# A change to a kernel

A Trainium2 kernel in raw Bass. Each change is traced through the code before it is run; then its result is given, and at the end why.

## The inputs

From the reference program:

~~~python
kernel_name = 'mk_xattn_seq_d2_seqx_r4_0f86f0'
~~~

The reference program's inputs, by name, type and shape:

~~~text
x: float32 [4, 512, 512]
ctx_2048: float32 [4, 64, 512]
mask_BxS2_bf1: bool [4, 64]
mask_BxS2_ik0: int32 [4, 64]
L0_xattn_ln1_w: float32 [512]
L0_xattn_ln1_b: float32 [512]
L0_xattn_q_w: float32 [512, 512]
L0_xattn_q_b: float32 [512]
L0_xattn_k_w: float32 [512, 512]
L0_xattn_k_b: float32 [512]
L0_xattn_v_w: float32 [512, 512]
L0_xattn_v_b: float32 [512]
L0_xattn_cproj_w: float32 [512, 512]
L0_xattn_cproj_b: float32 [512]
L0_xattn_ln2_w: float32 [512]
L0_xattn_ln2_b: float32 [512]
L0_xattn_fc_w: float32 [512, 2048]
L0_xattn_fc_b: float32 [2048]
L0_xattn_proj_w: float32 [2048, 512]
L0_xattn_proj_b: float32 [512]
L1_xattn_q_w: float32 [512, 512]
L1_xattn_q_b: float32 [512]
L1_xattn_kv_w: float32 [512, 1024]
L1_xattn_kv_b: float32 [1024]
L1_xattn_out_w: float32 [512, 512]
L1_xattn_out_b: float32 [512]
L1_xattn_postnorm_w: float32 [512]
L1_xattn_mlp_w1: float32 [512, 2048]
L1_xattn_mlp_b1: float32 [2048]
L1_xattn_mlp_w2: float32 [2048, 512]
L1_xattn_mlp_b2: float32 [512]
~~~

## The kernel

This version passes the check below. Parts that the changes do not touch are left out, as marked.

~~~python
from contextlib import ExitStack
import concourse.bass as bass
from concourse import mybir
F32 = mybir.dt.float32
F32R = mybir.dt.float32r
U8 = mybir.dt.uint8
I32 = mybir.dt.int32
ACT = mybir.ActivationFunctionType
ALU = mybir.AluOpType
AX_X = mybir.AxisListType.X
ds = bass.ds
P = 128
B, S, D = 4, 512, 512
C = 64
H, HD = 16, 32
INNER = 4 * D
KT = D // P
TT = S // P
# ... lines 19 to 24 left out
PRING = 5
NGRP = INNER // D
NCH = D // P
FC1_BANK = (0, 1, 2, 0)
HALF = TT // 2
PAIRS = HG // 2
ONE = 1
class Layer:
    def __init__(self, index, mlp_units, att_units):
        self.index = index
        self.units = att_units
        self.before = mlp_units
# ... lines 37 to 39 left out
NSTEP = len(STEPS)
# ... lines 41 to 48 left out
def fillers(c, last):
    if c < 2:
        names = (f"Q{c + 2}", f"K{c + 2}", f"KC{c + 2}")
    else:
        names = () if last else (f"nQ{c - 2}", f"nK{c - 2}", f"nKC{c - 2}")
    turns = c == 1 and not last
# ... lines 55 to 61 stand in the diff
    for c in range(G):
        turn = [(TURN + 0.5, 1, f"R{c + 1}")] if c + 1 < G else [] if last else [(TURN + 0.5, 1, "nR0")]
# ... lines 64 to 75 stand in the diff
    n = (lambda *us: []) if last else (lambda *us: [f"n{u}" for u in us])
    out = ["Q2", "V"] + p(0) + ["Q3"]
# ... lines 78 to 86 left out
def use0(u, kind=None):
    return FIRST0.index(u) if kind is None else BEGIN0[kind] + UNITS0[kind].index(u)
def since(b, per, n):
# ... lines 90 to 101 stand in the diff
    j, t = STEPS[i % NSTEP]
    return t in (1, 3) or (t == TT and j % 2 == 0)
# ... lines 104 to 109 left out
STACK = 16 * 13
def stack_count(c):
# ... lines 112 to 118 stand in the diff
            return es.enter_context(nc.sbuf_tensor(name, shape, dt))
        started = []
        def sem(name):
            started.append(es.enter_context(nc.semaphore(name)))
            return started[-1]
        bank = [es.enter_context(nc.psum_tensor(f"bank{i}", [P, 512], F32)) for i in range(8)]
        W = sb("W", [P, 4, 2, KT, D], F32R)
        raw = sb("raw", [P, 2, D], F32)
        ident = sb("ident", [P, P], F32)
# ... lines 128 to 141 left out
        FA = sb("FA", [P, max(NF_ATT, NF_MLP)], F32)
        def cut(arena, sizes):
            o, parts = 0, []
# ... lines 145 to 149 left out
        nT = rows_[0:H, 0:2 * P].rearrange("p (s n) -> p s n", s=2)
# ... lines 151 to 156 left out
        xT = xT_.rearrange("p (h k n) -> p h k n", h=2, k=KT)
# ... lines 158 to 164 left out
        tok_, ct_, pf_, sg_, oa_, nm_, qt_, kt_ = cut(FA, [
            TT * D, D, PRING * S, 2 * S, KT * S, 4 * 16, 2 * S, 2 * NK])
        qt = qt_.bitcast(F32R).rearrange("p (h n) -> p h n", h=2)
        kt = kt_.bitcast(F32R).rearrange("p (h n) -> p h n", h=2)
        pf = pf_.rearrange("p (r n) -> p r n", r=PRING)
# ... lines 170 to 175 stand in the diff
        nm_main, nm_ctx, nm = nm_[:, 0:16], nm_[:, 16:32], nm_[:, 32:48]
        xT0_, cT0_, qg_, KB_, VB_, kk_, KM_, first_, PT_, aT_ = cut(RA, [
            2 * KT * S, 2 * KT * P, 2 * 2 * S, 2 * G * HG * C, 2 * G * PAIRS * P, 2 * G * C,
            B * HG * C, P, 2 * PAIRS * 2 * S, 2 * KT * S])
# ... lines 180 to 197 left out
        yT_, g_, *ahead_ = cut(RA, [2 * KT * B * S, 2 * 4 * S] + 3 * [HALF * D])
        yT = yT_.rearrange("p (b h k n) -> p b h k n", b=B, h=2, k=KT)
        gs = g_.rearrange("p (h r n) -> p h r n", h=2, r=4)
        acc_, nt_ = cut(FA, [B * TT * D, TT * D])
        nt_ = nt_.rearrange("p (r t n) -> p r t n", r=2, t=HALF)
        nt, gf = nt_[:, 0, :, :], nt_[:, 1, :, :]
# ... lines 204 to 209 stand in the diff
        par_loaded = sem("par_loaded")
# ... lines 211 to 214 left out
        x_loaded = sem("x_loaded")
        c_loaded = sem("c_loaded")
# ... lines 217 to 219 left out
        pb_full = sem("pb_full")
        pb_free = sem("pb_free")
        act_out = sem("act_out")
# ... lines 223 to 241 left out
        xres_loaded = sem("xres_loaded")
# ... lines 243 to 248 stand in the diff
        w0_loaded = [sem(f"w0_loaded{i}") for i in range(4)]
# ... lines 250 to 267 left out
        acc_added = sem("acc_added")
# ... lines 269 to 283 left out
        def tokens(t):
            return t.rearrange("b (t p) d -> p b t d", p=P)
# ... lines 286 to 321 left out
        def wait_apart(eng, *waits):
            for sem_, v in waits:
                eng.wait_ge(sem_, v)
            eng.sem_inc(passed, 1)
        block = es.enter_context(nc.Block())
        @block.sync
        def _(sp):
            def inputs0(nb):
                sp.dma_start(tok0, tokens(x)[:, ds(nb, 1), :, :]).then_inc(tok_loaded, 16)
# ... lines 331 to 339 left out
            sp.dma_start(mask2, mask_int.rearrange("(o b) c -> o (b c)", o=1)).then_inc(mask_loaded, 16)
# ... lines 341 to 360 left out
            def attention0():
                src, dst = tokens(x), tokens(x1)
                def residual(b, t):
                    sp.dma_start(res0[:, t:t + 1, :], src[:, ds(b, 1), t:t + 1, :]).then_inc(res_loaded, 16)
                def store(b, t):
                    sp.dma_start(dst[:, ds(b, 1), t:t + 1, :], res0[:, t:t + 1, :]).then_inc(stored, 16)
                def batch(b, kind):
                    if kind != REAR:
                        wait_apart(sp, (pb0_full, since(b, USES0, BEGIN0[kind] - 2)))
                        inputs0(b + 1)
                    for t in range(TT):
                        if kind != FRONT:
                            sp.wait_ge(pb0_free, since(b, USES0, use0(f"pO{t}", kind) + 1))
                            store(b - 1, t)
                            wait_apart(sp, (stored, since(b, 64, 16 * (t + 1) - 64)))
                        residual(b, t)
                        if kind == REAR and t == 0:
                            wait_apart(sp, (w0_qo, 2 * KT + ONE))
                            for q in range(4):
                                tokens_ahead(LAYERS[0], q)
                    if kind == REAR:
                        for t in range(TT):
                            sp.wait_ge(pb0_free, since(b, USES0, use0(f"O{t}", kind) + 1))
                            store(b, t)
# ... lines 385 to 387 left out
                with sp.Fori(1, B - 1) as b:
# ... lines 389 to 395 stand in the diff
                def parts(x, nb, c):
                    for half in range(2):
                        wait_apart(sp, (stacked[c % 2][half], at(0, nb, STACK, stack_count(c - 2) if c >= 2 else 0)))
                    sp.dma_start((q_parts, k_parts)[x][c % 2], (qt, kt)[x].bitcast(F32)).then_inc(parted[x][c % 2], 16)
                def stack(nb, c, half, xs=(0, 1)):
                    to = stacked[c % 2][half]
                    heads = slice(2 * half, 2 * half + 2)
                    for x in xs:
                        dst_, src_, order_ = ((QS, q_parts, (0, 0, 1)), (KS, k_parts, (0, 1, 0)))[x]
                        wait_apart(sp, (parted[x][c % 2], at(0, nb, 32, 16 * (c // 2 + 1))))
                        rows_of = src_[c % 2].rearrange("(j p) h n -> p j h n", p=HD)
                        for r, part in enumerate(order_):
                            sp.dma_start(dst_[r * HD:(r + 1) * HD, c % 2, heads, :].bitcast(F32),
                                         rows_of[:, heads, part, :]).then_inc(to, 16)
# ... lines 410 to 413 left out
                def max_row(nb, c):
                    sp.dma_start(QS[ROWMAX:ROWMAX + 1, c % 2, :, :].rearrange("o j (q n) -> o (j q) n", n=P).bitcast(F32),
                                 nT[:, c % 2, :].bitcast(F32)).then_inc(maxed[c % 2], 16)
                def residual(b):
                    sp.dma_start(tok, src[:, ds(b, 1), :, :]).then_inc(xres_loaded, 16)
                def batch(b, last):
# ... lines 420 to 432 left out
                    for c in range(G):
# ... lines 434 to 440 left out
                        if last and c == G - 1:
                            wait_apart(sp, (pb_full, at(0, b, USES, use1(f"R{G - 1}", last) + 1)),
                                       (parted[0][1], at(0, b, 32, 32)), (parted[1][1], at(0, b, 32, 32)))
                            for q in range(2):
                                tokens_ahead(LAYERS[1], q)
# ... lines 446 to 452 stand in the diff
                            parts(0, nb, nc_)
                        sums(HG * c)
                        if ahead:
                            pair(0, (0,))
                            wait_apart(sp, (pb_free, at(0, b, USES, use1(f"{pre}KC{nc_}", last) + 1)))
                            parts(1, nb, nc_)
                        sums(HG * c + 1)
                        if not (last and c == G - 1):
                            u = f"R{c + 1}" if c + 1 < G else "nR0"
                            wait_apart(sp, (pb_free, at(0, b, USES, use1(u, last) + 1)))
# ... lines 463 to 474 left out
                    for t in range(TT):
                        wait_apart(sp, (pb_free, at(0, b, USES, use1(f"O{t}", last) + 1)))
                        sp.dma_start(dst[:, ds(b, 1), t:t + 1, :], tok[:, t:t + 1, :]).then_inc(stored1, 16)
                for b in range(B):
                    sp.wait_ge(layer_stored[b], 16 + ONE)
                sp.dma_start(brow[:, :], w["out_b"].partition_broadcast(P)).then_inc(brow_loaded, 16)
                sp.wait_ge(rows_set, 16 * 8 + ONE)
                for c in range(2):
                    sp.wait_ge(pb_free, use1(f"nQ{c}", first=True) + 1 + ONE)
                    parts(0, 0, c)
# ... lines 485 to 487 left out
                    sp.wait_ge(pb_free, use1(f"nKC{c}", first=True) + 1 + ONE)
# ... lines 489 to 494 stand in the diff
                    batch(b, False)
                batch(B - 1, True)
            def first_inputs1():
# ... lines 498 to 503 stand in the diff
                    for rows_of, n, src in ((QS[ROWMASK:ROWMASK + 1, slot, :, :], S, ones),
                                            (KS[ROWMASK:ROWMASK + 1, slot, :, 0:S], S, zeros),
                                            (KS[ROWMAX:ROWMAX + 1, slot, :, 0:S], S, ones),
                                            (KS[ROWMAX:ROWMAX + 1, slot, :, S:NK], C, ones)):
                        sp.dma_start(rows_of.bitcast(F32), src[:, 0:n].unsqueeze(1).to_broadcast([1, HG, n]))\
                            .then_inc(rows_set, 16)
            def mlp(L):
                if L.index == 0:
# ... lines 512 to 531 left out
                else:
# ... lines 533 to 538 left out
                    onto(1)
                    onto(2)
                    sp.wait_ge(normed, applied(L, 4) + ONE)
                    tokens_ahead(L, 7)
# ... lines 543 to 548 stand in the diff
                    sp.dma_start(dst[:, b, :, :],
                                 acc_[:, b * TT * D:(b + 1) * TT * D].rearrange("p (t d) -> p t d", d=D))\
                        .then_inc(layer_stored[b], 16)
# ... lines 552 to 555 left out
            for b in range(B):
                sp.wait_ge(layer_stored[b], 32 + ONE)
        @block.gpsimd
        def _(pool):
            pool.sem_inc(ident_ready, ONE)
            pool.memset(ident[:], 0.0).then_inc(ident_ready, 1)
# ... lines 562 to 620 left out
            def mlp_group_weights(L, g):
# ... lines 622 to 627 left out
                elif g == 0:
                    pool.wait_ge(pb_full, at(0, B - 1, USES, use1("KC3", True) + 1))
                elif g == 1 and L.index == 0:
                    pool.wait_ge(pb0_full, since(B - 1, USES0, use0("O3", REAR) + 1))
                elif g == 1:
                    pool.wait_ge(pb_full, at(0, B - 1, USES, use1("O3", True) + 1))
                else:
                    pool.wait_ge(a_full, base(L, NGRP * TT) + (g - 1) * B * TT + ONE)
# ... lines 636 to 669 left out
                def batch(b, kind, more=()):
                    if kind != FRONT:
                        residual(b, 1)
                    for c in range(1, G):
                        if c == G - 1 and kind != REAR:
                            spread(b + 1, b)
                        probs(b, c)
                        if kind == FRONT and c == 1:
                            weights_lo(1)
                        for _ in range(2):
                            next(more, None) if more else None
                    if kind != REAR:
                        probs(b + 1, 0)
                    else:
                        residual(b, 0)
# ... lines 685 to 695 left out
            def attention1():
                def batch(b, last):
                    more = mlp_group_weights(LAYERS[1], 0) if last else None
                    for n in range(BSTEP):
                        m, r = C if STEPS[n % NSTEP][1] == TT else P, n % PRING
                        if lo_by_pool(n):
                            wait_apart(pool, (p_exp, at(0, b, BSTEP, n + 1)))
                            pool.tensor_tensor(pl[0:m, r, :], pf[0:m, r, :], ph[0:m, r, :].bitcast(F32),
                                               ALU.subtract).then_inc(p_lo_pool, 1)
                        elif not hi_by_act(n):
                            wait_apart(pool, (p_exp, at(0, b, BSTEP, n + 1)), (pv_step, at(0, b, BSTEP, n - PRING + 1)))
                            pool.tensor_scalar(ph[0:m, r, :], pf[0:m, r, :], 1.0, 0.0,
                                               ALU.mult, ALU.add).then_inc(p_hi, 1)
                        if last and n >= 2 * NSTEP and n % 5 == 0:
                            next(more, None)
                        t, at_t = divmod(n - 3 * NSTEP, TT + 1)
                        if t >= 0 and at_t == 2:
                            wait_apart(pool, (xres_loaded, at(0, b, 16, 16)))
                            pool.tensor_tensor(tok[:, t, :], tok[:, t, :], brow[:, :], ALU.add).then_inc(xres_biased, 1)
                    if last:
                        for _ in more:
                            pass
# ... lines 718 to 733 left out
        def _(act):
# ... lines 735 to 752 left out
            def attention0():
# ... lines 754 to 798 left out
                def p_hi_(b, c):
                    act.wait_ge(o0_full, since(b, G, c - 1))
                    for a in range(PAIRS):
                        act.wait_ge(pt_full, since(b, 2 * G, 2 * c + a + 1))
                        act.activation(PT[:, c % 2, a, 0, :], bank[4 + a][:, :], ACT.Copy).then_inc(pt_hi, 1)
# ... lines 804 to 807 left out
                def batch(b, kind):
                    ahead = kind != REAR
                    if kind != FRONT:
                        o_hi_(b, G - 1, 1)
                    exp(b, 1)
                    q_hi(b, "Q2", kind, b)
                    p_hi_(b, 0)
                    if ahead:
                        sqrt(b + 1)
                        act.activation(cols[:, NPAR + 3:NPAR + 4], cols[:, NPAR:NPAR + 1], ACT.Exp)
                    values(b, kind)
                    q_hi(b, "Q3", kind, b)
                    p_hi_(b, 1)
                    if ahead:
                        context(b, kind)
                    exp(b, 2)
                    if ahead:
                        turned(b + 1, b, 0, kind)
                        turned(b + 1, b, 1, kind)
                        keys_hi(b + 1, b, kind)
                        turned(b + 1, b, 2, kind)
                    p_hi_(b, 2)
                    exp(b, 3)
                    if ahead:
                        turned(b + 1, b, 3, kind)
                    else:
                        sqrt_mlp(LAYERS[0], 0)
                    if kind != FRONT:
                        act.wait_ge(pb0_full, since(b, USES0, use0("pO3", kind) + 1))
                    o_hi_(b, 0)
                    o_hi_(b, 1)
                    if ahead:
                        q_hi(b, "nQ0", kind, b + 1)
                        exp(b + 1, 0)
                    else:
                        turned_mlp(LAYERS[0], 0, 0, 2)
                        turned_mlp(LAYERS[0], 0, 1, 3)
                    p_hi_(b, 3)
                    o_hi_(b, 2)
                    if ahead:
                        q_hi(b, "nQ1", kind, b + 1)
                    else:
                        o_hi_(b, 3)
                        turned_mlp(LAYERS[0], 0, 2, 2)
                        turned_mlp(LAYERS[0], 0, 3, 3)
                def weights_hi(i):
                    act.wait_ge(w0_loaded[i], 16 + ONE)
                    for k in range(KT):
                        act.activation(W[:, (1, 2, 0, 3)[i], 0, k, :], first_w[i][:, k, :], ACT.Copy).then_inc(w0_hi, 1)
# ... lines 857 to 872 left out
                batch(0, FRONT)
# ... lines 874 to 879 stand in the diff
                    act.wait_ge(pb_full, at(0, b, USES, n + 1))
                    return bank[n % 2]
                def hi(b, u, last=False, first=False):
                    kind = u.lstrip("n")
                    if kind[0] in "QK":
                        c = int(kind[-1])
                        own = b + 1 if u[0] == "n" and not first else b
# ... lines 887 to 896 stand in the diff
                        if not first:
# ... lines 898 to 900 left out
                    elif kind[0] == "Q":
                        act.activation(qt[:, 0, :], src[:, :], ACT.Identity, bias=par("q_b1", int(kind[1:])))\
                            .then_inc(act_out, 1)
                        return
                    else:
                        o, n = (S, C) if kind[1] == "C" else (0, S)
                        act.activation(kt[:, 0, o:o + n], src[:, 0:n], ACT.Identity, bias=par("k_b1", int(kind[-1])))\
                            .then_inc(act_out, 1)
                        return
                    act.activation(dst, src, ACT.Copy).then_inc(act_out, 1)
                def batch(b, last):
                    def exp(n):
# ... lines 913 to 927 left out
                        act.activation(pf[0:m, r, :], src, ACT.Exp, scale=SCALE1).then_inc(p_exp, 1)
# ... lines 929 to 933 left out
                    for c in range(G):
                        at_step = {s0 + n: u for s0, n, u in fillers(c, last)}
# ... lines 936 to 947 left out
                    def as_hi_(k):
                        if k == 0:
                            wait_apart(act, (pv_step, at(0, b, BSTEP, BSTEP)))
                        wait_apart(act, (pb_free, at(0, b, USES, use1(f"B{k}", last) + 1)))
# ... lines 952 to 964 left out
                    else:
# ... lines 966 to 971 left out
                        for u in range(2, 4):
# ... lines 973 to 979 stand in the diff
            def mlp(L):
                b1 = col["fc_b" if L.index == 0 else "mlp_b1"]
                def batch(b, g, ahead):
                    def gelu(i):
                        n = base(L, NGRP * NCH) + g * B * NCH + i
# ... lines 985 to 995 stand in the diff
                    gelu(3)
                    if ahead:
                        turned_mlp(L, b + 1, 2)
                        turned_mlp(L, b + 1, 3)
# ... lines 1000 to 1007 stand in the diff
            attention1()
            mlp(LAYERS[1])
        @block.vector
        def _(dve):
# ... lines 1012 to 1036 left out
            def norm_stats(L, nb):
                before = applied(L, 2 * nb - 1) if nb else 4 * B * L.index
                for h in range(2):
                    q = 2 * nb + h
                    dve.wait_ge(nt_loaded[q % 4], 16 * (2 * L.index + q // 4 + 1) + ONE)
# ... lines 1042 to 1075 left out
            def split_lo(dst, src, hi, sem_):
                dve.tensor_tensor(dst, src, hi.bitcast(F32), ALU.subtract).then_inc(sem_, 1)
# ... lines 1078 to 1102 left out
            def attention0():
# ... lines 1104 to 1256 left out
                batch(0, FRONT)
# ... lines 1258 to 1272 stand in the diff
                        t = int(kind[1:])
                        m = C if t == TT else P
                        split_lo(VP[0:m, t, :, HD:2 * HD], src[0:m, :].rearrange("p (h d) -> p h d", h=H),
                                 VP[0:m, t, :, 0:HD], pb_free)
                    elif kind[0] == "Q":
                        dve.scalar_tensor_tensor(out=qt[:, 1, :], in0=src[:, :], scalar=par("q_b1", int(kind[1:])),
                                                 in1=qt[:, 0, :].bitcast(F32), op0=ALU.add,
                                                 op1=ALU.subtract).then_inc(pb_free, 1)
                    else:
                        o, n = (S, C) if kind[1] == "C" else (0, S)
                        dve.scalar_tensor_tensor(out=kt[:, 1, o:o + n], in0=src[:, 0:n], scalar=par("k_b1", int(kind[-1])),
                                                 in1=kt[:, 0, o:o + n].bitcast(F32), op0=ALU.add,
                                                 op1=ALU.subtract).then_inc(pb_free, 1)
# ... lines 1286 to 1298 left out
                def max_turned(b, u, nb, c, last=False, first=False):
                    n = use1(u, last, first)
                    dve.wait_ge(pb_full, at(0, b, USES, n + 1))
                    dve.wait_ge(maxed[c % 2], at(0, nb, 32, 16 * (c // 2)))
                    dve.tensor_copy(nT[:, c % 2, :], bank[n % 2][0:H, 0:P]).then_inc(pb_free, 1)
                def batch(b, last):
# ... lines 1305 to 1318 left out
                    def inverse(q):
# ... lines 1320 to 1322 left out
                        part = s_early[:, q * P:(q + 1) * P]
                        dve.reciprocal(part, part).then_inc(r_ready, 1)
# ... lines 1325 to 1328 left out
                    def scaled(k):
# ... lines 1330 to 1332 left out
                        dve.wait_ge(pb_full, at(0, b, USES, n + 1))
                        dve.tensor_tensor(oa[:, k, :], bank[n % 2][:, :], oa[:, k, :], ALU.mult).then_inc(pb_free, 1)
# ... lines 1335 to 1340 left out
                    for c in range(G):
                        at_step = {s0 + n + 1: u for s0, n, u in fillers(c, last)}
# ... lines 1343 to 1404 left out
                    for t in range(TT):
                        n = use1(f"O{t}", last)
                        dve.wait_ge(pb_full, at(0, b, USES, n + 1))
                        dve.wait_ge(xres_biased, at(0, b, TT, t + 1))
                        dve.tensor_tensor(tok[:, t, :], bank[n % 2][:, :], tok[:, t, :], ALU.add).then_inc(pb_free, 1)
# ... lines 1410 to 1427 left out
            def mlp(L):
                def batch(b, g, ahead):
                    n0_ = base(L, NGRP * NCH) + g * B * NCH
                    def gelu(i):
                        dve.wait_ge(g_act, b * NCH + (n0_ + i + 1 + ONE))
                        if i == 0:
                            dve.wait_ge(a_full, b * NCH + (n0_ + ONE))
                        dve.tensor_copy(gs[:, 0, i, :], gf[:, i % 2, :]).then_inc(g_hi, 1)
                        dve.wait_ge(g_hi, b * NCH + (n0_ + i + 1 + ONE))
                        split_lo(gs[:, 1, i, :], gf[:, i % 2, :], gs[:, 0, i, :], g_lo)
                    def onto_bias(ts):
                        dve.wait_ge(acc_loaded[b], 16 * (L.index + 1) + ONE)
                        dve.wait_ge(brow_loaded, 16 * (2 * L.index + 2) + ONE)
                        for t in ts:
                            a = acc_[:, ds(b * (TT * D) + t * D, D)]
                            dve.tensor_tensor(a, a, brow[:, :], ALU.add).then_inc(biased, 1)
                    gelu(0)
                    if ahead:
                        norm_stats(L, b + 1)
                    gelu(1)
                    if ahead:
                        norm_inverse(L, b + 1)
# ... lines 1450 to 1456 stand in the diff
                        turned_mlp(L, b + 1, 1)
                    gelu(3)
                    if ahead:
                        turned_mlp(L, b + 1, 2)
                        turned_mlp(L, b + 1, 3)
                    if g == 0:
                        onto_bias(range(HALF if b else 0, TT))
                    for t in range(TT):
                        dve.wait_ge(a_full, b * NCH + (n0_ + t + 1 + ONE))
                        if g == 0:
                            dve.wait_ge(biased, at(base(L, TT), b, TT, t + 1))
                        a = acc_[:, ds(b * (TT * D) + t * D, D)]
                        dve.tensor_tensor(a, bank[4 + t][:, :], a, ALU.add).then_inc(acc_added, 1)
# ... lines 1470 to 1477 stand in the diff
            mlp(LAYERS[1])
        @block.tensor
        def _(pe):
# ... lines 1481 to 1493 left out
            def attention0():
# ... lines 1495 to 1641 left out
                pe.transpose(bank[7][:, 0:NPAR], par_rows, ident[0:NPAR, 0:NPAR]).then_inc(par_turned, 1)
# ... lines 1643 to 1655 left out
                batch(0, FRONT)
                pe.wait_ge(w0_qo, 2 * KT + ONE)
# ... lines 1658 to 1663 stand in the diff
                    n = use1(u, last, first)
                    pe.wait_ge(pb_free, at(0, b, USES, n - 1))
                    return bank[n % 2]
                def project(b, u, part, parts, last=False, first=False):
                    kind = u.lstrip("n")
# ... lines 1669 to 1681 stand in the diff
                    else:
                        if first:
# ... lines 1684 to 1690 stand in the diff
                            start, stop = (k, a, d) == (0, 0, 0), (k, a) == (KT - 1, 1)
                            if kind[0] == "V":
                                t = int(kind[1:])
                                m = C if t == TT else P
                                src = cT[:, a, k, :] if t == TT else xT[:, a, k, t * P:(t + 1) * P]
                                op = pe.matmul(dst[0:m, :], src, W[:, 2, d, k, :], start=start, stop=stop)
                            else:
                                c = int(kind[-1])
                                src, m = (cT, C) if kind[:2] == "KC" else (xT, S)
                                op = pe.matmul(dst[:, 0:m], W[:, "QK".index(kind[0]), a, k, c * P:(c + 1) * P],
                                               src[:, d, k, :], start=start, stop=stop)
                    if part == parts - 1:
                        op.then_inc(pb_full, 1)
                def max_step(nb, c, i):
# ... lines 1705 to 1708 left out
                    if t < TT:
                        pe.matmul(bank[2 + i % 2][:, :], QS[0:ROWMAX, c % 2, j, t * P:(t + 1) * P],
                                  KS[0:ROWMAX, c % 2, j, 0:S], start=True, stop=True).then_inc(mm_full, 1)
# ... lines 1712 to 1716 left out
                def max_turn(b, u, nb, c, last=False, first=False):
                    dst = free(b, u, last, first)
                    wait_apart(pe, (nm_ready, at(0, nb, G, c + 1)))
                    pe.transpose(dst[0:H, 0:P], nm, ident[:, :]).then_inc(pb_full, 1)
                def batch(b, last):
# ... lines 1722 to 1744 left out
                    def output(t, ks):
# ... lines 1746 to 1753 left out
                        if KT - 1 in ks:
                            op.then_inc(pb_full, 1)
                    def spread_inverse(k):
# ... lines 1757 to 1761 left out
                        else:
                            for q in range(TT):
                                op = pe.matmul(dst[:, q * P:(q + 1) * P], pick_last[:, q * P:(q + 1) * P], s_last,
# ... lines 1765 to 1771 stand in the diff
                            scores(NSTEP * c + i)
# ... lines 1773 to 1777 left out
                            if i in at_step:
                                u, part, n = at_step[i]
                                project(b, u, part, n, last)
# ... lines 1781 to 1810 left out
                    output(0, range(KT - 1, KT))
# ... lines 1812 to 1819 stand in the diff
                            max_step(0, 0, i)
                        project(0, f"nV{t}", part, 2, first=True)
# ... lines 1822 to 1824 left out
                with pe.Fori(0, B - 1) as b:
                    batch(b, False)
                batch(B - 1, True)
            def mlp(L):
                def batch(b, g, ahead):
# ... lines 1830 to 1843 left out
                    def fc2(i):
                        if i == 0:
                            wait_apart(pe, (acc_added, b * NCH + (n + ONE)))
                        pe.wait_ge(g_lo, b * NCH + (n + i + 1 + ONE))
                        for t in range(TT):
                            for a, d in HL:
                                op = pe.matmul(bank[4 + t][:, :], gs[:, a, i, t * P:(t + 1) * P],
                                               W[:, slot + 1, d, i, :],
                                               start=(i == 0 and a == 0 and d == 0),
# ... lines 1853 to 1866 stand in the diff
                    fc1(3)
# ... lines 1868 to 1876 left out
                if L.index == 0:
                    pe.wait_ge(pb0_free, since(B - 1, USES0, use0("O3", REAR) + 1))
                else:
                    pe.wait_ge(pb_free, at(0, B - 1, USES, use1("O3", True) + 1))
                for b in range(B):
# ... lines 1882 to 1889 stand in the diff
            mlp(LAYERS[1])
_WEIGHTS = {
# ... lines 1892 to 1900 left out
def kernel(**inputs):
# ... lines 1902 to 1906 left out
    def dram_in(name):
# ... lines 1908 to 1911 left out
        return nc.dram_tensor(f"in_{name}_dram", a.shape, mybir.dt.from_np(a.dtype), kind="ExternalInput").ap()
    main = [dram_in(n) for n in ("x", "ctx_2048", "mask_BxS2_bf1", "mask_BxS2_ik0")]
    weights = {k: dram_in(v) for k, v in _WEIGHTS.items()}
# ... lines 1915 to 1920 stand in the diff
~~~

## The check

Each version is built for the chip and then run in the instruction-level simulator with its race detector on. The run must end, and the outputs must be finite and agree with the reference within bounds. A version can fail by a data race, a semaphore race, a deadlock, NaN or inf, wrong values, a read of memory that it has not written, or a refusal by the build. The simulator fills memory that was never written with NaN and refuses most reads of bytes that still belong to an earlier tile. The race detector takes semaphore waits and drains, with what follows from them, as order. Queue order serves between TensorE's matmuls and transposes, except in the row-tile case below; on another engine it does not order a compute instruction's write after an earlier compute instruction's read, whatever the distance. It also counts as data races, when nothing orders them, two engines on one PSUM bank and 32-partition quadrant, reads included; two matmuls from different row tiles of one tiling mode into one bank and quadrant; and two Pool instructions in which different Q7 cores both read or both write the same 16 partitions, the cores being counted from each operand's start partition. A wait on an engine's compute instruction covers its earlier compute instructions. Most reads of SBUF or PSUM bytes last written under another tensor's name are refused, padding included.

## Change 1, to the kernel above

~~~diff
--- before.py
+++ after.py
@@ -55,7 +55,7 @@
     spans = ((1, 5), (6, 5), (11, 1)) if turns else ((1, 6), (7, 5), (12, 1))
     plan = [(s0, n, u) for (s0, n), u in zip(spans, names)]
     if turns:
-        plan += [(s0, 1, f"nT{k}") for k, s0 in enumerate((12, 13, 15, 18))] + [(19, 1, "nC")]
+        plan += [(s0, 1, f"nT{k}") for k, s0 in enumerate((12, 13, 14, 15))] + [(16, 1, "nC")]
     return plan
 def results(last):
     out = []
@@ -64,12 +64,14 @@
         out += [u for _, _, u in sorted(fillers(c, last) + turn)]
     out += [f"B{k}" for k in range(KT)] if last else ["nV0", "nV1", "B0", "nV2", "B1", "nV3", "B2", "nV4", "B3"]
     return out + [f"O{t}" for t in range(TT)]
-FIRST = ([f"nT{k}" for k in range(KT)] + ["nC", "nQ0", "nK0", "nKC0", "nQ1", "nK1", "nKC1"]
+FIRST = (["nC", "nQ0", "nK0", "nKC0", "nQ1", "nK1", "nKC1"]
          + [f"nV{t}" for t in range(TT)] + ["nR0", f"nV{TT}"])
 def first_max(t, part):
     at = 2 * t + part
     return range((5 * at + 1) // 2, (5 * (at + 1) + 1) // 2)
-BODIES1 = {False: results(False), True: results(True)}
+ORDERS1 = {False: results(False), True: results(True)}
+BODIES1 = {last: [u for u in us if u[:2] != "nT"] for last, us in ORDERS1.items()}
+FIRST_X = {"nKC0": (0, 1), "nK1": (2, 3)}
 FIRST0 = ["C", "T0", "K0", "T1", "K1", "T2", "T3", "Q0", "Q1"]
 def results0(first, last):
     p = (lambda *ts: []) if first else (lambda *ts: [f"pO{t}" for t in ts])
@@ -90,12 +92,12 @@
     return b * per + ((max(n, 0) if isinstance(b, int) and b == 0 else n) + ONE)
 def split_by_act(names):
     return [u for u in names if u.lstrip("n")[0] not in "RBO"]
-USES, SPLITS = len(BODIES1[False]), len(split_by_act(BODIES1[False]))
+USES, SPLITS = len(BODIES1[False]), len(split_by_act(ORDERS1[False]))
 def use1(u, last=False, first=False):
     return FIRST.index(u) if first else len(FIRST) + BODIES1[last].index(u)
 def split1(u, last=False, first=False):
     return split_by_act(FIRST).index(u) if first else \
-        len(split_by_act(FIRST)) + split_by_act(BODIES1[last]).index(u)
+        len(split_by_act(FIRST)) + split_by_act(ORDERS1[last]).index(u)
 def hi_by_act(i):
     return True
 def lo_by_pool(i):
@@ -112,7 +114,7 @@
     return 16 * 7 if c < 2 else STACK
 def at(base, b, per, n):
     return b * per + (base + max(n, 0) + ONE)
-def program(nc, x, ctx, mask_bool, mask_int, w, x1, xm, x2, q_parts, k_parts, out):
+def program(nc, x, ctx, mask_bool, mask_int, w, x1, xm, x2, q_parts, k_parts, x_turned, out):
     es = ExitStack()
     with es:
         def sb(name, shape, dt):
@@ -170,6 +172,7 @@
         sg = sg_.rearrange("p (r n) -> p r n", r=2)
         oa = oa_.rearrange("p (k n) -> p k n", k=KT)
         tok = tok_.rearrange("p (t n) -> p t n", t=TT)
+        tokT = tok_.rearrange("p (k n) -> p k n", k=KT)
         ctok = ct_[0:C, :]
         s_early = ct_[C:C + EARLY, :]
         s_last = ct_[3 * HD:3 * HD + HG * TT, 0:P]
@@ -204,6 +207,7 @@
         ahead_ = [t.bitcast(F32).rearrange("p (t n) -> p t n", t=HALF) for t in ahead_]
         late = pf_[:, 0:2 * HALF * D].rearrange("p (r t n) -> p r t n", r=2, t=HALF)
         raws = [[nt, gf] + [ahead_[(q - 1) % 3] for q in range(2, 2 * B)] for _ in LAYERS]
+        x_stage = {nb: [nt_[:, 0, k % 2, :] if nb < B - 1 else pf[:, k, :] for k in range(KT)] for nb in range(1, B)}
         raws[1][2:4] = [late[:, 0, :, :], late[:, 1, :, :]]
         halves = [nt, gf] + (2 * B - 2) * [nt]
         ident_ready = sem("ident_ready")
@@ -243,6 +247,11 @@
         xres_biased = sem("xres_biased")
         stored1 = sem("stored1")
         rows_set = sem("rows_set")
+        x_full = sem("x_full")
+        x_hi = sem("x_hi")
+        x_moved = sem("x_moved")
+        x_stored = [sem(f"x_stored{i}") for i in range(2)]
+        x_split = sem("x_split")
         stored = sem("stored")
         layer_stored = [sem(f"layer_stored{b}") for b in range(B)]
         raw_loaded = [es.enter_context(nc.semaphore(f"raw_loaded{i}")) for i in range(2)]
@@ -389,7 +398,8 @@
                     batch(b, BODY)
                 batch(B - 1, REAR)
             def inputs1(nb):
-                sp.dma_start(tok, tokens(xm)[:, ds(nb, 1), :, :]).then_inc(x_loaded, 16)
+                if not (isinstance(nb, int) and nb == 0):
+                    sp.dma_start(tokT, x_turned[ds(nb, 1), :, :, :].rearrange("o p k n -> p (o k) n")).then_inc(x_loaded, 16)
                 sp.dma_start(ctok, ctx[ds(nb, 1), :, :].rearrange("o c d -> (o c) d")).then_inc(c_loaded, 16)
             def attention1():
                 src, dst = tokens(xm), tokens(x2)
@@ -446,7 +456,7 @@
                         if c:
                             sums(HG * c - 1)
                         if c == 2 and not last:
-                            wait_apart(sp, (pb_full, at(0, b, USES, use1(f"nT{KT - 1}") + 1)))
+                            wait_apart(sp, (x_split, at(0, b, KT, KT)))
                             residual(b)
                         if ahead:
                             wait_apart(sp, (pb_free, at(0, b, USES, use1(f"{pre}Q{nc_}", last) + 1)))
@@ -489,6 +499,11 @@
                     parts(1, 0, c)
                     for half in range(2):
                         stack(0, c, half, (1,) if c == 0 else (0, 1))
+                    if c == 0:
+                        for k in range(KT):
+                            x_store(B - 1, k)
+                for i in range(2):
+                    sp.wait_ge(x_stored[i], 16 * (B - 1) * KT // 2 + ONE)
                 sp.wait_ge(pb_free, use1("nR0", first=True) + 1 + ONE)
                 max_row(0, 0)
                 with sp.Fori(0, B - 1) as b:
@@ -498,6 +513,9 @@
                 for b in range(2):
                     sp.wait_ge(layer_stored[b], 16 + ONE)
                 inputs1(0)
+            def x_store(nb, k):
+                sp.wait_ge(x_moved, KT * nb + k + 1 + ONE)
+                sp.dma_start(x_turned[nb, :, k, :], x_stage[nb][k]).then_inc(x_stored[k % 2], 16)
             def constant_rows1():
                 sp.wait_ge(f_full, NGRP * NCH * B + ONE)
                 for slot in range(2):
@@ -543,6 +561,9 @@
                 for b in range(B):
                     if b == 2 and L.index == 0:
                         first_inputs1()
+                    if b >= 2 and L.index == 0:
+                        for k in range(KT):
+                            x_store(b - 1, k)
                     if b == B - 1 and L.index == 0:
                         constant_rows1()
                     sp.wait_ge(acc_added, NGRP * TT * B * (L.index + 1) - (B - 1 - b) * TT + ONE)
@@ -874,6 +895,19 @@
                 with act.Fori(1, B - 1) as b:
                     batch(b, BODY)
                 batch(B - 1, REAR)
+            def x_out(nb, k):
+                act.wait_ge(x_full, KT * nb + k + 1 + ONE)
+                src = bank[3 if nb < B - 1 else 2 + k % 2][:, :]
+                if nb == 0:
+                    act.activation(xT[:, 0, k, :], src, ACT.Copy).then_inc(x_hi, 1)
+                else:
+                    v = KT * (nb - 1) + k
+                    if nb < B - 1 and v > 1:
+                        act.wait_ge(x_stored[k % 2], 16 * (v // 2) + ONE)
+                    elif nb == B - 1 and k == 0:
+                        act.wait_ge(layer_stored[1], 16 + ONE)
+                        act.wait_ge(layer_stored[2], 16 + ONE)
+                    act.activation(x_stage[nb][k], src, ACT.Copy).then_inc(x_moved, 1)
             def attention1():
                 def full(b, u, last, first):
                     n = use1(u, last, first)
@@ -887,10 +921,14 @@
                         if not (first and c == 0):
                             wait_apart(act, (parted["QK".index(kind[0])][(c + 1) % 2],
                                              at(0, own, 32, 16 * ((c - 1) // 2 + 1) if c else 0)))
+                    if kind[0] == "T":
+                        k = int(kind[1:])
+                        if k == 0:
+                            wait_apart(act, (x_loaded, at(0, b, 16, 16)))
+                        act.activation(xT[:, 0, k, :], tokT[:, k, :], ACT.Copy).then_inc(act_out, 1)
+                        return
                     src = full(b, u, last, first)
-                    if kind[0] == "T":
-                        dst, src = xT[:, 0, int(kind[1:]), :], src[:, :]
-                    elif kind == "C":
+                    if kind == "C":
                         dst, src = cT[:, 0, :, :], src[:, 0:KT * C].rearrange("p (k n) -> p k n", k=KT)
                     elif kind[0] == "V":
                         t = int(kind[1:])
@@ -973,7 +1011,11 @@
                             turned_mlp(LAYERS[1], 0, u, 2 + u % 2)
                 act.activation(cols[:, NPAR + 3:NPAR + 4], cols[:, NPAR:NPAR + 1], ACT.Exp)
                 for u in split_by_act(FIRST):
+                    for k in FIRST_X.get(u, ()):
+                        x_out(B - 1, k)
                     hi(0, u, first=True)
+                for i in range(2):
+                    act.wait_ge(x_stored[i], 16 * (B - 1) * KT // 2 + ONE)
                 with act.Fori(0, B - 1) as b:
                     batch(b, False)
                 batch(B - 1, True)
@@ -985,11 +1027,18 @@
                         wait_apart(act, (f_full, b * NCH + (n + 1 + ONE)), (g_lo, b * NCH + (n - min(i, 1) + ONE)))
                         act.activation(gf[:, i % 2, :], bank[FC1_BANK[i]][:, :], ACT.Gelu_apprx_tanh,
                                        bias=cols[:, b1 + g * NCH + i:b1 + g * NCH + i + 1]).then_inc(g_act, 1)
+                    leaving = L.index == 0 and g == NGRP - 1 and b > 0
                     gelu(0)
                     gelu(1)
                     if ahead:
                         sqrt_mlp(L, b + 1)
+                    if leaving:
+                        x_out(b - 1, 0)
+                        x_out(b - 1, 1)
                     gelu(2)
+                    if leaving:
+                        x_out(b - 1, 2)
+                        x_out(b - 1, 3)
                     if ahead:
                         turned_mlp(L, b + 1, 0)
                         turned_mlp(L, b + 1, 1)
@@ -1000,8 +1049,12 @@
                 for b in range(B):
                     batch(b, 0, b < B - 1)
                 for g in range(1, NGRP):
-                    with act.Fori(0, B) as b:
-                        batch(b, g, False)
+                    if L.index == 0 and g == NGRP - 1:
+                        for b in range(B):
+                            batch(b, g, False)
+                    else:
+                        with act.Fori(0, B) as b:
+                            batch(b, g, False)
             act.wait_ge(consts, 2 + ONE)
             attention0()
             mlp(LAYERS[0])
@@ -1258,15 +1311,19 @@
                 with dve.Fori(1, B - 1) as b:
                     batch(b, BODY)
                 batch(B - 1, REAR)
+            def x_lo(k):
+                dve.wait_ge(x_hi, k + 1 + ONE)
+                split_lo(xT[:, 1, k, :], bank[3][:, :], xT[:, 0, k, :], x_moved)
             def attention1():
                 def lo(b, u, last=False, first=False):
                     kind = u.lstrip("n")
                     dve.wait_ge(act_out, at(0, b, SPLITS, split1(u, last, first) + 1))
-                    src = bank[use1(u, last, first) % 2]
                     if kind[0] == "T":
                         k = int(kind[1:])
-                        split_lo(xT[:, 1, k, :], src[:, :], xT[:, 0, k, :], pb_free)
-                    elif kind == "C":
+                        split_lo(xT[:, 1, k, :], tokT[:, k, :], xT[:, 0, k, :], x_split)
+                        return
+                    src = bank[use1(u, last, first) % 2]
+                    if kind == "C":
                         split_lo(cT[:, 1, :, :], src[:, 0:KT * C].rearrange("p (k n) -> p k n", k=KT),
                                  cT[:, 0, :, :], pb_free)
                     elif kind[0] == "V":
@@ -1450,7 +1507,14 @@
                         norm_apply(L, 2 * b + 2)
                     if g == 0 and b:
                         onto_bias(range(HALF))
+                    leaving = L.index == 0 and g == NGRP - 1 and b == 1
+                    if leaving:
+                        x_lo(0)
+                        x_lo(1)
                     gelu(2)
+                    if leaving:
+                        x_lo(2)
+                        x_lo(3)
                     if ahead:
                         turned_mlp(L, b + 1, 0)
                         norm_apply(L, 2 * b + 3)
@@ -1470,8 +1534,12 @@
                 for b in range(B):
                     batch(b, 0, b < B - 1)
                 for g in range(1, NGRP):
-                    with dve.Fori(0, B) as b:
-                        batch(b, g, False)
+                    if L.index == 0 and g == NGRP - 1:
+                        for b in range(B):
+                            batch(b, g, False)
+                    else:
+                        with dve.Fori(0, B) as b:
+                            batch(b, g, False)
             attention0()
             mlp(LAYERS[0])
             attention1()
@@ -1658,6 +1726,15 @@
                 with pe.Fori(1, B - 1) as b:
                     batch(b, BODY)
                 batch(B - 1, REAR)
+            def x_turn(nb, k):
+                if k == 0:
+                    pe.wait_ge(acc_added, (NGRP - 1) * B * TT + (nb + 1) * TT + ONE)
+                pe.wait_ge(x_moved, KT * nb + k - (nb == B - 1 and k > 0) + ONE)
+                for t in range(TT):
+                    at_t = nb * TT * D + t * D + k * P
+                    op = pe.transpose(bank[3 if nb < B - 1 else 2 + k % 2][:, t * P:(t + 1) * P],
+                                      acc_[:, at_t:at_t + P], ident[:, :])
+                op.then_inc(x_full, 1)
             def attention1():
                 U = LAYERS[1].before
                 def free(b, u, last, first):
@@ -1669,13 +1746,7 @@
                     nb = b if first else b + 1
                     n = use1(u, last, first)
                     dst = free(b, u, last, first) if part == 0 else bank[n % 2]
-                    if kind[0] == "T":
-                        k = int(kind[1:])
-                        if k == 0:
-                            wait_apart(pe, (x_loaded, at(0, nb, 16, 16)))
-                        for t in range(TT):
-                            op = pe.transpose(dst[:, t * P:(t + 1) * P], tok[:, t, k * P:(k + 1) * P], ident[:, :])
-                    elif kind == "C":
+                    if kind == "C":
                         wait_apart(pe, (c_loaded, at(0, nb, 16, 16)))
                         for k in range(KT):
                             op = pe.transpose(dst[:, k * C:(k + 1) * C], ctok[:, k * P:(k + 1) * P], ident[0:C, 0:C])
@@ -1684,7 +1755,7 @@
                             pe.wait_ge(pb_free, use1("nC", first=True) + 1 + ONE)
                             pe.wait_ge(w_lo, U + {"Q": KT, "K": 3 * KT, "V": 5 * KT}[kind[0]] + ONE)
                         elif kind == "Q0":
-                            wait_apart(pe, (pb_free, at(0, b, USES, use1("nC", last) + 1)))
+                            wait_apart(pe, (pb_free, at(0, b, USES, use1("nC", last) + 1)), (x_split, at(0, b, KT, KT)))
                         mine = [(k, a, d) for k in range(KT) for a, d in HL]
                         mine = mine[len(mine) * part // parts:len(mine) * (part + 1) // parts]
                         for k, a, d in mine:
@@ -1765,7 +1836,8 @@
                                                start=True, stop=True)
                         op.then_inc(pb_full, 1)
                     for c in range(G):
-                        at_step = {s0 + part: (u, part, n) for s0, n, u in fillers(c, last) for part in range(n)}
+                        at_step = {s0 + part: (u, part, n) for s0, n, u in fillers(c, last) for part in range(n)
+                                   if u[:2] != "nT"}
                         ahead = not (last and c == G - 1)
                         nb, nc_ = (b, c + 1) if c + 1 < G else (b + 1, 0)
                         for i in range(NSTEP):
@@ -1812,8 +1884,11 @@
                     for t in range(1, TT):
                         output(t, range(KT))
                 for u in FIRST[:FIRST.index("nV0")]:
+                    for k in FIRST_X.get(u, ()):
+                        x_turn(B - 1, k)
                     project(0, u, 0, 1, first=True)
                 pe.wait_ge(consts, 5 + ONE)
+                pe.wait_ge(x_moved, KT * B + ONE)
                 for t in range(TT):
                     for part in range(2):
                         for i in first_max(t, part):
@@ -1853,14 +1928,23 @@
                                                stop=(i == NCH - 1 and a == 1))
                             if i == NCH - 1:
                                 op.then_inc(a_full, 1)
+                    leaving = L.index == 0 and g == NGRP - 1 and b > 0
                     fc1(0)
                     fc1(1)
+                    if leaving:
+                        x_turn(b - 1, 0)
                     fc2(0)
+                    if leaving:
+                        x_turn(b - 1, 1)
                     fc1(2)
+                    if leaving:
+                        x_turn(b - 1, 2)
                     if ahead:
                         evacuated(L, b + 1, 0)
                         turn_mlp(L, b + 1, 0)
                     fc2(1)
+                    if leaving:
+                        x_turn(b - 1, 3)
                     if ahead:
                         evacuated(L, b + 1, 1)
                         turn_mlp(L, b + 1, 1)
@@ -1882,8 +1966,12 @@
                     batch(b, 0, b < B - 1)
                 for g in range(1, NGRP):
                     pe.wait_ge(w_lo, L.before + L.units + (g + 1) * 2 * KT + ONE)
-                    with pe.Fori(0, B) as b:
-                        batch(b, g, False)
+                    if L.index == 0 and g == NGRP - 1:
+                        for b in range(B):
+                            batch(b, g, False)
+                    else:
+                        with pe.Fori(0, B) as b:
+                            batch(b, g, False)
             attention0()
             mlp(LAYERS[0])
             attention1()
@@ -1915,6 +2003,7 @@
     between = [nc.dram_tensor(n, (B, S, D), F32, kind="Internal").ap() for n in ("after_att0", "after_layer0", "after_att1")]
     out = nc.dram_tensor("out_0_dram", (B, S, D), F32, kind="ExternalOutput").ap()
     parts = [nc.dram_tensor(n, (2, P, 2, m), F32, kind="Internal").ap() for n, m in (("q_parts", S), ("k_parts", NK))]
-    program(nc, *main, weights, *between, *parts, out)
+    x_turned = nc.dram_tensor("x_turned", (B, P, KT, S), F32, kind="Internal").ap()
+    program(nc, *main, weights, *between, *parts, x_turned, out)
     r = run_bass_kernel_spmd(nc, [arrays], core_ids=[0])
     return r.results[0]["out_0_dram"]
~~~

### Trace

1. The hunks in order.
 - `fillers`: the `nT` turns move to steps 12 to 15 and `nC` to 16.
 - `FIRST`, `BODIES1`, `ORDERS1`, `SPLITS`: `nT` leaves the PSUM use count but stays in the ACT split count.
 - New DRAM tensor `x_turned`; new view `tokT` over `tok_`; `x_stage` over `nt_` (nb 1, 2) and `pf` (nb 3).
 - New semaphores `x_full`, `x_hi`, `x_moved`, `x_stored[2]`, `x_split`.
 - SP: `inputs1` loads `tokT` from `x_turned`, except for nb = 0; residual waits on `x_split`; `x_store` goes into `attention1` and the layer 0 store loop.
 - ACT: `x_out`; `T` units read `tokT`; unrolled last group in layer 0.
 - DVE: `x_lo`; `T` units read `tokT` and increment `x_split`; same unrolling.
 - PE: `x_turn` transposes `acc_` into bank 3 (2 and 3 for nb = 3); the `T` branch goes; same unrolling.

2. Counts of the split order. `FIRST` loses four names in both counts, consistently. In the body, `split1` uses `ORDERS1`, which still holds `nT0..3`, and ACT still increments `act_out` once for each. `use1` uses `BODIES1` without them, and PE, ACT and DVE no longer touch a bank for them. PE filters them from `at_step` with `if u[:2] != "nT"`. The counts agree.

3. `x_moved` for nb = 0. PE `x_turn(0, k)` waits for k, ACT `x_out(0, k)` waits `x_full` k + 1 and raises `x_hi`, DVE `x_lo(k)` waits `x_hi` k + 1 and raises `x_moved` to k + 1. So bank 3 is handed PE to ACT to DVE and back. The last trip leaves 4, and `x_turn(1, 0)` waits for 4. For nb = 1, 2 ACT raises it, reaching 12. Increments by DVE and ACT do not mix, since ACT's fifth needs `x_full` 5, which needs four from DVE.

4. nb = 3 alternates banks 2 and 3. `x_turn(3, 0)` waits 12; k = 1 waits 12 + 1 - 1 = 12; k = 2 waits 13, meaning bank 2 was copied by k = 0; k = 3 waits 14. Each reuse follows its reader. `pe.wait_ge(x_moved, KT * B + ONE)` is 16 before the first max steps, which use banks 2 and 3. Closed.

5. Stage reuse. With v = 4(nb - 1) + k, v = 2 waits for `x_stored[0]` at 16, v = 7 waits for `x_stored[1]` at 48. Each is the store two earlier in the same slot. In total each semaphore gets 6 stores over nb 1 to 3, and the constant is 16 * 3 * 4 // 2 = 96. One DMA is in flight per semaphore in nb 1 and 2, since the next copy waits for the earlier store. For nb = 3 a full 96 is waited for. Agreed.

6. Could the handshake hang? In batch 2 of group 3, SP reaches `x_store(1, 0)` after `first_inputs1`, which needs only stores 0 and 1. ACT's k = 2 needs x_stored[0] at 16, which that gives. `constant_rows1` waits for all of `f_full`, but in iteration 3 the `x_store(2, k)` calls stand before it. PE's batch 3 can go on. No cycle shows.

7. The arena FA is shared by view. `tok_` takes floats 0..2047 (`TT * D` = 4 * 512), `ct_` 2048..2559 (`D`), `pf_` 2560..5119. In the MLP `acc_` takes 0..8191: batch 0 at 0, batch 1 at 2048..4095, batch 2 at 4096..6143, batch 3 at 6144..8191; `nt_` starts at 8192. The body of `cut` is left out, but its start at `o = 0` and the waits on particular `layer_stored` entries match this placing.
 `x_stage[3]` is `pf[:, 0..3, :]`, 2560..4607, over acc batches 1 and 2. ACT waits `layer_stored[1]` and `[2]`, and its `x_full` wait for `x_turn(3, 0)` covers PE's earlier reads of batches 1 and 2. That closes for `pf`.

8. Now `ctok = ct_[0:C, :]`, floats 2048..2559 on partitions 0 to 63: that is `acc_` of batch 1, t = 0. Who writes and who reads it late in layer 0?
 Writer: SP at b == 2 calls `first_inputs1()`, whose whole wait is `for b in range(2): sp.wait_ge(layer_stored[b], 16 + ONE)`. Then `inputs1(0)` skips `tokT` but still issues `sp.dma_start(ctok, ctx[...])`.
 New reader: PE in batch b = 2 of group 3 has `leaving` true and calls `x_turn(1, k)`, reading `acc_[:, at_t:at_t + P]` with `at_t = 1 * 2048 + t * 512 + k * 128`. For t = 0 and k = 0..3 that is 2048..2559 exactly.

9. Does anything order the read before that write? SP's store of batch 1 waits `acc_added` at 4 * 4 * 4 - (4 - 1 - 1) * 4 = 56. `x_turn(1, 0)` waits (4 - 1) * 4 * 4 + 2 * 4 = 56 as well. Both start from the same event. SP then stores batch 1, waits for its completion (16), and loads ctx. The store's completion says only that the DMA has read `acc_`; it says nothing of PE.
 SP's first wait that depends on these transposes is `x_store(1, k)` on `x_moved`, and the lines put it after `first_inputs1()`. PE's `x_turn(1, 3)` comes only after `fc1(2)` and `fc2(1)` of batch 2. No wait on `c_loaded` stands before it either, so the opposite order is not established. The other possible link, `acc_added` of batch 2, is waited for by SP only later in iteration 2.

10. Could the two queues be ordered by something else? The Trainium skill's overview page states that engines run in parallel and synchronise only through semaphores. A DMA write from SP and a PE read of the same partitions and columns therefore stay unordered. Before the change PE did not read `acc_` there, so waiting for the store sufficed for the known readers; the added transposes are a further reader that the wait does not cover.

11. Other operands. A transpose of fp32 SBUF into PSUM, ACT copies from PSUM, DVE with one PSUM input in `x_lo`, and SBUF to DRAM DMA are all legal forms. Where `xT_` lies beside the MLP buffers is in left-out lines. For nb = 0 the removed `x_loaded` PE wait is not needed, since `xT` is filled directly; for later batches ACT waits `x_loaded` at k = 0, and `x_split` guards the residual load over `tok`.

12. Weighing. The counts, banks and stage slots close. The ctx load over acc batch 1 against `x_turn(1, k)` has no ordering on any schedule, and late transposes may even read ctx values. The detector should report the unordered access before wrong numbers are compared. The forecast is a data race in SBUF.

Verdict before the run: it fails with a data race (chance of passing: 5 in 100).

### Result

The version failed with a data race.

~~~text
RaceCondition: Single-core race (core 0)
WRITE(FA) without proper synchronization with prior op READ(FA) which is PE instruction #2634, but this WRITE is only synchronized with PE instructions through #2609. The current op is SDMA packets on HWDGE queue of SP (qSPDynamicHW) engines 0,1,2,3,4,5,6,7,8,9,10,11,12,13,14,15 (#79 on engine 0).
Prior Instruction I-9952 :  PE Matmult wait:S[x_moved]>=5 out=[dt.float32@bank3_set:[[512, 128], [1, 128]]] in=[dt.float32@ident_set:[[128, 128], [1, 128]], dt.float32@FA_set+2048:[[10432, 128], [1, 128]]] start_tensor_calc=True stop_tensor_calc=True is_transpose=True tile_size=(128, 128) tile_position=(0, 0) 
Current Instruction I-237 :  SP DMACopy wait:S[layer_stored1]>=17 out=[dt.float32@FA_set+2048:[[10432, 64], [1, 512]]] in=[dt.float32@in_ctx_2048_dram_set:[[512, 64], [1, 512]]] queue=qSPDynamicHW mode=Copy oob_is_err=True cce_op=AluOpType.bypass single_packet=False ant_dge_precooked=False  update:S[c_loaded]+=16
~~~

## Trying a fix

Steps 8 and 9 found it: the `ctok` write at FA_set+2048 (I-237), after S[layer_stored1]>=17, meets `x_turn(1, 1)`'s read (x_moved>=5). Reordering supplies `x_moved` 8. Likewise, ACT's first `qt` write needs `x_store(2, k)` finished over `nt_`: `x_stored` 64.

~~~diff
--- before.py
+++ after.py
@@ -560,9 +560,9 @@
                     tokens_ahead(L, 7)
                 for b in range(B):
-                    if b == 2 and L.index == 0:
-                        first_inputs1()
                     if b >= 2 and L.index == 0:
                         for k in range(KT):
                             x_store(b - 1, k)
+                    if b == 2 and L.index == 0:
+                        first_inputs1()
                     if b == B - 1 and L.index == 0:
                         constant_rows1()
@@ -1011,4 +1011,6 @@
                             turned_mlp(LAYERS[1], 0, u, 2 + u % 2)
                 act.activation(cols[:, NPAR + 3:NPAR + 4], cols[:, NPAR:NPAR + 1], ACT.Exp)
+                for i in range(2):
+                    act.wait_ge(x_stored[i], 16 * (B - 2) * KT // 2 + ONE)
                 for u in split_by_act(FIRST):
                     for k in FIRST_X.get(u, ()):
~~~

`x_store(1, 3)` waits for ACT's copy of the last transpose of batch 1, so the context load follows every read. A bare wait before the stores would deadlock, because `x_out(1, 2)` needs `x_store(1, 0)`. Four earlier stores per semaphore make 64, and batch 3's stores follow that wait. The unprinted placing of `xT_` beside the MLP buffers remains the main risk. Chance of passing: 77 in 100.

The patched version passed the check.

The run confirms the reordered load together with the new ACT wait, though not on a chip; neither hunk ran alone. "`x_turn(1, 1)`'s read (x_moved>=5)" is wrong: with `ONE` = 1 that wait is `x_turn(1, 0)`; `x_turn(1, 1)` waits for 6. The patch cures the fault and gives up the earlier context load. The ACT wait also holds back `nC`, which writes no `qt`; it could stand before `nQ0`.

## Why change 1 failed

A store's completion proves that the DMA has finished with its source, not that another engine's reader has. Before the change PE did not read `acc_` there, so `layer_stored` sufficed. Now the refill must also come after the transposes, an order that the waits on `x_moved` in `x_store(1, k)` give once they stand before it. The same rule covers the `x_stage` slots: `x_moved` tells SP that a slot is filled, and `x_stored` tells ACT that it has been read; no run showed the `qt` write as a fault.

A chip is exposed too: the Trainium skill's overview says engines synchronise only through semaphores, so late transposes could read ctx values into `x_turned`.

The trace in hindsight. The forecast was right. Steps 8 and 9 decided it, and both hold: the message confirms the address and the wait on `layer_stored[1]` at 17; the two counts of 56 follow from the code.

Recounted: 56 on both sides in step 9, 96 in step 5, 12 and 16 in steps 3 and 4, all hold.

Step 5 counted the stores but did not ask who reuses the `x_stage` bytes over `nt_` afterwards; `qt_` starts inside them, at 8256. Step 12's "stage slots close" is therefore too wide: in the printed lines nothing made ACT's first `qt` write wait for the last stores of batch 2.

Step 7 rested on the left-out body of `cut`; the printed address settles offset 2048. Step 11 left the place of `xT_` open, on left-out lines; the patched version keeps those writes and passes, which settles it for the simulator only.

To carry over. When a change adds a later reader of a buffer on another engine, check each write that refills those bytes, also under another view: a wait for the old reader does not by itself cover the new one.
